# A change to a kernel

A Trainium2 kernel in raw Bass. Each change is traced through the code before it is run; then its result is given, and at the end why.

## The inputs

From the reference program:

~~~python
kernel_name = 'mk_prb_d1_jaxref_r4_e641d0'
_drawn_inputs = setup_inputs
def setup_inputs(seed: int=0):
    np.random.seed(seed)
    _w = jnp.asarray
    def _L0_attn_setup():
        import jax, jax.numpy as jnp
        import numpy as np
        B, S, H, NH = (1, 1024, 256, 16)
        DH = H // NH
        def _split_heads(x):
            b, s, h = x.shape
            return jnp.transpose(x.reshape(b, s, NH, DH), (0, 2, 1, 3))
        key = jax.random.key(seed)
        ks = jax.random.split(key, 9)
        sc = 0.02
        return {'queries': jax.random.normal(ks[0], (B, S, H), jnp.float32), 'keys': jax.random.normal(ks[1], (B, S, H), jnp.float32), 'values': jax.random.normal(ks[2], (B, S, H), jnp.float32), 'Wq_w': jax.random.normal(ks[3], (H, H), jnp.float32) * sc, 'Wq_b': jax.random.normal(ks[4], (H,), jnp.float32) * sc, 'Wk_w': jax.random.normal(ks[5], (H, H), jnp.float32) * sc, 'Wk_b': jax.random.normal(ks[6], (H,), jnp.float32) * sc, 'Wv_w': jax.random.normal(ks[7], (H, H), jnp.float32) * sc, 'Wv_b': jax.random.normal(ks[8], (H,), jnp.float32) * sc}
    _L0_attn_in = _L0_attn_setup()
    def _L0_ffn_setup():
        import jax, jax.numpy as jnp
        import numpy as np
        MAX_VAL = 100.0
        key = jax.random.key(seed)
        k1, k2, k3 = jax.random.split(key, 3)
        B, S, D_IN, D_OUT = (4, 2048, 256, 256)
        x = jax.random.normal(k1, (B, S, D_IN), dtype=jnp.float32)
        weights = jax.random.normal(k2, (D_OUT, D_IN), dtype=jnp.float32)
        scale = jnp.ones((D_OUT,), dtype=jnp.float32)
        bias = jax.random.normal(k3, (D_OUT,), dtype=jnp.float32)
        return {'x': x, 'weights': weights, 'scale': scale, 'bias': bias}
    _L0_ffn_in = _L0_ffn_setup()
    _d = {'L0_attn_queries': _L0_attn_in['queries'], 'L0_attn_keys': _L0_attn_in['keys'], 'L0_attn_values': _L0_attn_in['values'], 'L0_attn_Wq_w': _L0_attn_in['Wq_w'], 'L0_attn_Wq_b': _L0_attn_in['Wq_b'], 'L0_attn_Wk_w': _L0_attn_in['Wk_w'], 'L0_attn_Wk_b': _L0_attn_in['Wk_b'], 'L0_attn_Wv_w': _L0_attn_in['Wv_w'], 'L0_attn_Wv_b': _L0_attn_in['Wv_b'], 'L0_ffn_weights': _L0_ffn_in['weights'], 'L0_ffn_scale': _L0_ffn_in['scale'], 'L0_ffn_bias': _L0_ffn_in['bias']}
    _x0 = _d['L0_attn_queries']
    _d['L0_attn_queries'] = jax.random.normal(jax.random.fold_in(jax.random.key(seed), 1), (16, 1024, 256), dtype=_x0.dtype)
    del _x0
    return _d
def setup_inputs(seed=0):
    import zlib
    import numpy as np
    out = dict(_drawn_inputs(seed))
    spreads = {'L0_ffn_scale': (1.0, 0.2)}
    factors = {'L0_attn_keys': 8.0,
     'L0_attn_values': 8.0,
     'L0_attn_Wq_w': 8.0,
     'L0_attn_Wq_b': 8.0,
     'L0_attn_Wk_w': 8.0,
     'L0_attn_Wk_b': 55.889,
     'L0_attn_Wv_w': 8.0,
     'L0_attn_Wv_b': 64.0}
    for name, (base, spread) in spreads.items():
        noise = np.random.default_rng([zlib.crc32(name.encode()), seed]).standard_normal(out[name].shape)
        drawn = base * np.exp(spread * noise) if base else spread * noise
        out[name] = jnp.asarray(drawn.astype(out[name].dtype))
    for name, factor in factors.items():
        out[name] = (out[name] * factor).astype(out[name].dtype)
    return out
~~~

## The kernel

This version passes the check below. Parts that the changes do not touch are left out, as marked.

~~~python
import itertools
from contextlib import ExitStack
import concourse.bass as bass
from concourse import mybir
FP32 = mybir.dt.float32
BF16 = mybir.dt.bfloat16
FP32R = mybir.dt.float32r
ALU = mybir.AluOpType
ACT = mybir.ActivationFunctionType
AX = mybir.AxisListType
def attention_block(nc: bass.Bass, x, keys_t, values_t, wq_t, bq, wk_t, bk, wv_t, bv, wf_t, scale, bias, out):
    P = 128
    NB, S, H = x.shape
    T = keys_t.shape[1]
    NH = 16
    DH = H // NH
    EPS = 1e-5
    LIMIT = 100.0
    BANK = 512
    IC = H // P
    HALF = NH // 2
    GROUP = 4
    J = H * 4 // S * 4
    NST = S // P
    NTH = T // BANK
    NTC = T // P
    NA = S // BANK
    TERMS = (0, 0, 1)
    KTERMS = (0, 1, 0)
    KS = len(TERMS) * DH
    MROWS = 3
    KM = KS + MROWS
    SIDES = 2
    SIDE = P // SIDES
    PAIRS = HALF // SIDES
    LOADS = SIDES * 2 * len(TERMS) * 16
    QUADS = HALF // GROUP * NA * (NTC // 2)
    UNITS = QUADS * GROUP
    DUOS = UNITS // 2
    TILES = HALF * NST * NTH
    LOWEST = -3.0e38
    EXP_SCALE = float(DH) ** -0.5
    ctx = ExitStack()
    with ctx:
        def sb(name, shape, dt):
            return ctx.enter_context(nc.sbuf_tensor(name, shape, dt))
        def sem(name):
            return ctx.enter_context(nc.semaphore(name))
        recip_dram = nc.dram_tensor("recip", (HALF, S), FP32, kind="Internal").ap()
# ... lines 50 to 54 left out
        kdiff_f = kdiff[:, :, :].bitcast(FP32)
        excess = sb("excess", [P, BANK], FP32)
        vones = sb("vones", [P, NTC, NH, DH, 2], FP32)
        probs = sb("probs", [P, 2 * GROUP, 2 * BANK], FP32)
        parts = sb("parts", [P, 2, S], FP32)
        parts_r = parts[:, :, :].bitcast(FP32R)
        proj = sb("proj", [P, 2, BANK], FP32)
        QUARTERS = P // 32
        QUARTER = S // QUARTERS
        mrows = proj[:, 0, 0:QUARTER]
        ROWS = SIDES * QUARTERS * 16
# ... lines 66 to 69 left out
        xnT_low = sb("xnT_low", [P, NA, IC, BANK], FP32R)
        xnT_high_f = xnT_high[:, :, :, :].bitcast(FP32)
        dense = sb("dense", [P, 2, BANK], FP32)
        base_new = sb("base_new", [P, NA, J * H], FP32)
        base_cur = sb("base_cur", [P, NA, J * H], FP32)
        taken = sb("taken", [P, 2, BANK], FP32)
        fin = sb("fin", [P, 2, S], FP32)
        wq_high = sb("wq_high", [P, IC, H], FP32R)
        wq_low = sb("wq_low", [P, IC, H], FP32R)
        wf_sb = sb("wf_sb", [P, IC, H], FP32R)
        affine = sb("affine", [P, 2, H], FP32)
        sums = sb("sums", [P, HALF * S // P], FP32)
        ident = sb("ident", [P, P], FP32)
        identb = sb("identb", [P, P], BF16)
        mx = sb("mx", [P, 2, NST, HALF, NTH], FP32)
        mneg = sb("mneg", [P, NST, HALF], FP32)
        mrest = sb("mrest", [P, NST, HALF], FP32)
        mcols = sb("mcols", [P, NST, 32], BF16)
        mparts = mcols[:, :, 0:SIDES * MROWS * PAIRS].rearrange("p t (s k i) -> p t s k i", s=SIDES, k=MROWS)
        stats = sb("stats", [P, NA, J, 6], FP32)
        meanvar = sb("meanvar", [P, NA, J, 2], FP32)
        rstd = sb("rstd", [P, NA, J], FP32)
        shift = sb("shift", [P, NA, J], FP32)
        newton = sb("newton", [P, NA, J], FP32)
        varp = sb("varp", [P, NA, J], FP32)
        const = sb("const", [P, 5], FP32)
        bq_sb = sb("bq_sb", [P, 2], FP32)
        bk_sb = sb("bk_sb", [P, 2], FP32)
        C_EPS, C_MHALF, C_3HALF, C_MONE, C_ONE = (const[:, i:i + 1] for i in range(5))
        ones_row = vones[0:1, 0, 0:HALF, :, 1]
        keys_sb = probs[:, 0:2, :]
        vals_sb = probs[:, 2:4, :]
        wk_sb = probs[:, 4, 0:BANK].rearrange("p (c o) -> p c o", c=IC)
        wv_sb = probs[:, 4, BANK:2 * BANK].rearrange("p (c o) -> p c o", c=IC)
        wft_sb = probs[:, 5, 0:BANK].rearrange("p (c o) -> p c o", c=IC)
        sign_sb = probs[:, 5, BANK:2 * BANK].rearrange("p (c o) -> p c o", c=IC)
        wq_sb = probs[:, 6, BANK:2 * BANK].rearrange("p (c o) -> p c o", c=IC)
        key_proj = base_new[:, :, :].rearrange("p o (a t) -> p o a t", a=NTH)
        key_parts = [base_cur[:, :, :], fin[:, :, :]]
        diff_parts = [qstack[1][:, k, :].rearrange("p (o t) -> p o t", o=2) for k in range(2)]
        key_parts_r = [part.bitcast(FP32R) for part in key_parts]
        start_diff = qstack[1][:, PAIRS // 2:, :].rearrange("p i (k t) -> p (i k) t", k=2)
        start_excess = [excess[:, :], probs[:, 4, 0:BANK]]
        scale_row = probs[0:1, 7, 0:H]
        bv_row = probs[0:1, 7, H:2 * H]
        bias_row = probs[0:1, 7, 2 * H:3 * H]
        score_ps = [ctx.enter_context(nc.psum_tensor(f"score_ps{i}", [P, 2 * BANK], FP32)) for i in range(2)]
        value_ps = ctx.enter_context(nc.psum_tensor("value_ps", [P, BANK], FP32))
        RING = 3
        ring = [ctx.enter_context(nc.psum_tensor(f"ring{i}", [P, BANK], FP32)) for i in range(RING)]
        s_id = sem("s_id")
        s_ones = sem("s_ones")
        s_wk = sem("s_wk")
        s_wv = sem("s_wv")
        s_wf = sem("s_wf")
        s_wq = sem("s_wq")
        s_kp = sem("s_kp")
        s_kr = sem("s_kr")
        s_kc = sem("s_kc")
        s_ks = sem("s_ks")
        s_kd = sem("s_kd")
        s_ke = sem("s_ke")
        s_kf = sem("s_kf")
        s_kx = sem("s_kx")
        s_relu = sem("s_relu")
        s_go = sem("s_go")
        s_vp = sem("s_vp")
        s_vr = sem("s_vr")
        s_sc = sem("s_sc")
        s_wh = sem("s_wh")
        s_xs = sem("s_xs")
        s_xh = sem("s_xh")
        s_aff = sem("s_aff")
        s_sg = sem("s_sg")
        s_ws = sem("s_ws")
        s_xin = sem("s_xin")
        s_stats = sem("s_stats")
        s_mv = sem("s_mv")
        s_rc = sem("s_rc")
        s_rstd = sem("s_rstd")
        s_xn = sem("s_xn")
        s_xT = sem("s_xT")
        s_xTc = sem("s_xTc")
        s_q = sem("s_q")
        s_qr = sem("s_qr")
        s_qc = sem("s_qc")
        s_split = sem("s_split")
        s_load = [[sem(f"s_load{i}{g}") for g in range(2)] for i in range(2)]
        s_f = sem("s_f")
        s_dense = sem("s_dense")
        s_clip = sem("s_clip")
        s_nrm = sem("s_nrm")
        s_base = sem("s_base")
        s_badd = sem("s_badd")
        s_bcopy = sem("s_bcopy")
        s_mm = sem("s_mm")
        s_mx = sem("s_mx")
        s_mc = sem("s_mc")
        s_ms = sem("s_ms")
        s_mT = sem("s_mT")
        s_mrow = sem("s_mrow")
        s_rows = [sem(f"s_rows{i}") for i in range(2)]
        s_scores = sem("s_scores")
        s_probs = sem("s_probs")
        s_pv = sem("s_pv")
        s_taken = sem("s_taken")
        s_pack = sem("s_pack")
        s_keep = sem("s_keep")
        s_spread = sem("s_spread")
        s_gather = [sem(f"s_gather{i}") for i in range(2)]
        s_rec = sem("s_rec")
        s_norm = sem("s_norm")
        s_res = sem("s_res")
        s_out = sem("s_out")
        def wait(eng, s, value):
            if not (isinstance(value, int) and value <= 0):
                eng.wait_ge(s, value)
        def quad_of(q):
            return q // (NA * NTC // 2), q // (NTC // 2) % NA, q % (NTC // 2)
        def unit_of(u):
            g, a, tp = quad_of(u // GROUP)
            return 2 * g + u % 2, a, 2 * tp + u % GROUP // 2
        def ring_order(jobs, first):
            return [(*job, (first + n) % RING) for n, job in enumerate(jobs)]
        JOBS = [[("dense", k, None) for k in range(2 * NA)] + [("project", a, 1) for a in range(NA)],
                [("turn", a, None) for a in range(NA)] + [("project", a, 0) for a in range(NA)]]
        JOB_DUOS = [[2, 4, 6, 8, 11, 13], [1, 3, 7, 9]]
        LEAD = 48
        ROWS_DUO = 22
        RECIP_UNIT = 14
        AGGREGATE_DUO = 23
        KEY_JOBS = ring_order([(n % 2, n // 2) for n in range(2 * NTH)], 0)
        VALUE_JOBS = ring_order([(n,) for n in range(NTC // 2)], len(KEY_JOBS))
        SCALE_BANK = (len(KEY_JOBS) + len(VALUE_JOBS)) % RING
        STACKED = SIDES * len(KTERMS) * 16
        assert all(len(j) % 2 == 0 for j in JOBS) and TILES == 4 * DUOS
        assert (TILES - LEAD) // 4 + 1 < ROWS_DUO
        OCTET = [(1, 0, 0), (1, 1, 0), (0, 0, "difference"), (0, 1, 0), (1, 0, 1), (0, 1, 1), (0, 0, 1), (1, 1, 1)]
        STANDS = [(1, 2), (3, 2)]
        assert TILES // 8 * 8 == TILES and LEAD % 8 == 0 and sum(map(sum, STANDS)) == len(OCTET)
        def is_difference(n):
            return OCTET[n % 8][2] == "difference"
        def joins_difference(n):
            return OCTET[n % 8] == (0, 0, 1)
        def differences(n):
            return sum(is_difference(k) for k in range(n + 1))
        def maxima_of(d):
            before, behind = STANDS[d % 2]
            n = LEAD + d // 2 * 8 + d % 2 * sum(STANDS[0])
            return range(n, n + before), range(n + before, n + before + behind)
        def reductions(n):
            return n + 1 - differences(n)
        DIFFS, REDS = differences(TILES - 1), reductions(TILES - 1)
        START = [(0, g, st, i) for g in range(2) for st in range(NST) for i in range(2)]
        FIRST_ROWS = len(START)
        START += [(1, 0, st, i) for st in range(LEAD // 8) for i in range(2)]
        START_DENSE = {5: 2, 9: 3}
        START_ROWS = FIRST_ROWS + 4
        START_STATS = FIRST_ROWS + 5
        assert START_ROWS < len(START)
        def start_plan():
            banks, bank = [], -(1 + SIDES * len(START)) % RING
            for j in range(len(START)):
                at = {}
                for what in ("rows", 0, 1):
                    if what != "rows" or j == START_ROWS:
                        at[what] = bank % RING
                        bank += 1
                banks.append(at)
            assert bank % RING == 0
            return banks
        MORE = SIDES * len(START) - (DIFFS + differences(LEAD - 1))
        def eased(hh, n):
            return hh * DIFFS + differences(n) + MORE
        def made(hh, n):
            return hh * REDS + reductions(n) - MORE
        def duo_job(hh, some, d):
            return JOBS[hh][JOB_DUOS[hh].index(d)] if some and d in JOB_DUOS[hh] else None
        def plan(hh, some, rows_duo):
            duos, tile, bank = [], hh * (UNITS + len(JOBS[0])), 0
            for d in range(DUOS):
                at = {}
                job = duo_job(hh, some, d)
                for what in ("first", "between", "second", "behind"):
                    if {"between": job and job[0] != "dense", "behind": job and job[0] == "dense"}.get(what, True):
                        at[what] = tile % 2
                        tile += 1
                for n in itertools.chain(*maxima_of(d)):
                    at[n] = bank % RING
                    bank += 1
                if d == rows_duo:
                    at["rows"] = bank % RING
                    bank += 1
                duos.append(at)
            assert bank % RING == 0
            return duos
        def place(b, hh, n):
            if n >= TILES:
                if hh == 1 and isinstance(b, int) and b == NB - 1:
                    return None
                b, hh, n = (b, 1, n - TILES) if hh == 0 else (b + 1, 0, n - TILES)
            g, st = divmod(n // 8, NST)
            i, other, th = OCTET[n % 8]
            return b, hh, g ^ other, 2 * g + i, st, th
        def run(eng, half_step):
            half_step(0, 1, True, (0, 0), None, False, True)
            with nc.Fori(1, NB - 1, engines=bass.OrderedEngineSet([eng.engine]), hint_back_edge=True) as b:
                half_step(b, 0, True, (b - 1, 1), (b - 1, 0), True, False)
                half_step(b, 1, True, (b, 0), (b - 1, 1), False, True)
            half_step(NB - 1, 0, True, (NB - 2, 1), (NB - 2, 0), False, False)
            half_step(NB - 1, 1, True, (NB - 1, 0), (NB - 2, 1), False, False)
            half_step(NB, 0, False, (NB - 1, 1), (NB - 1, 0), False, False)
            half_step(NB, 1, False, None, (NB - 1, 1), False, False)
        block = ctx.enter_context(nc.Block())
        @block.sync
        def _(sp):
            def load_x(b):
                sp.dma_start(xin[:, :, :, :], x[b].rearrange("(a p j) c -> p a j c", p=P, j=J)).then_inc(s_xin, 16)
            def stack_keys(oc, th, landed):
                keys = slice(th * BANK, (th + 1) * BANK)
                for side in range(SIDES):
                    for r, term in enumerate(KTERMS):
                        row = side * SIDE + r * DH
                        sp.dma_start(kstack_f[row:row + DH, oc * PAIRS:(oc + 1) * PAIRS, keys],
                                     key_parts[term][side * SIDE:(side + 1) * SIDE, oc, keys]).then_inc(landed, 16)
            def stack_start_differences():
                for side in range(SIDES):
                    for r, term in enumerate(KTERMS):
                        row = side * SIDE + r * DH
                        sp.dma_start(start_diff[row:row + DH, :, :].bitcast(FP32),
                                     diff_parts[term].bitcast(FP32)[side * SIDE:(side + 1) * SIDE, 0, :]
                                     ).then_inc(s_kd, 16)
            def stack_lead_differences():
                for pair in range(2):
                    for side in range(SIDES):
                        for r, term in enumerate(KTERMS):
                            row = side * SIDE + r * DH
                            sp.dma_start(start_diff[row:row + DH, pair, :].bitcast(FP32),
                                         diff_parts[term].bitcast(FP32)[side * SIDE + pair:(side + 1) * SIDE:PAIRS, 1, :]
                                         ).then_inc(s_ke, 16)
            def stack_differences():
                for side in range(SIDES):
                    for r, term in enumerate(KTERMS):
                        row = side * SIDE + r * DH
                        sp.dma_start(kdiff_f[row:row + DH, :, :],
                                     diff_parts[term].bitcast(FP32)[side * (SIDE + 2):(side + 1) * SIDE:PAIRS, :, :]
                                     ).then_inc(s_kf, 16)
            def fixed(value):
                return value if isinstance(value, int) else sp.to_reg(value)
            def pack_sums(b, hh):
                first, second = fixed((b * 4 + hh * 2 + 2) * 32), fixed((b * 4 + hh * 2 + 2) * 32)
                sp.wait_ge(s_gather[0], first)
                sp.wait_ge(s_gather[1], second)
                sp.dma_start(sums[:, :], fin[0:P:DH, 1, :]).then_inc(s_pack, 16)
            def spread_reciprocals(b, hh):
                sp.wait_ge(s_rec, b * 2 + hh + 1)
                sp.dma_start(recip_dram.rearrange("h (c s) -> (h c) s", s=HALF * S // P), sums[:, :]).then_inc(s_keep, 16)
                sp.wait_ge(s_keep, (b * 2 + hh + 1) * 16)
                sp.dma_start(fin[:, 1, :], recip_dram.unsqueeze(1).broadcast_to([HALF, DH, S])).then_inc(s_spread, 16)
            def load_queries(b, hh, g):
                for side in range(SIDES):
                    for pair in (2 * g, 2 * g + 1):
                        for r, term in enumerate(TERMS):
                            row = side * SIDE + r * DH
                            sp.dma_start(qstack_f[hh][row:row + DH, pair, :],
                                         parts[side * SIDE + pair:(side + 1) * SIDE:PAIRS, term, :]
                                         ).then_inc(s_load[hh][g], 16)
            def gather(b, hh, a):
                before, now = fixed((b * 2 + hh) * 16), fixed(b * 8 + hh * 4 + a + 1)
                if a == 0:
                    wait(sp, s_out, before)
                sp.wait_ge(s_taken, now)
                g = a // NA
                for side in range(SIDES):
                    row = side * SIDE + g * 2 * DH
                    sp.dma_start(fin[row:row + 2 * DH, :, (a % NA) * BANK:(a % NA + 1) * BANK],
                                 taken[side * SIDE:(side + 1) * SIDE, a % 2, :]).then_inc(s_gather[a % 2], 16)
            def load_rows(b, hh):
                sp.wait_ge(s_mrow, b * 2 + hh + 1)
                for side in range(SIDES):
                    for quarter in range(QUARTERS):
                        row = quarter * 32 + side * MROWS * PAIRS
                        sp.dma_start(qstack_f[hh][side * SIDE + KS:side * SIDE + KM, :, quarter * QUARTER:(quarter + 1) * QUARTER],
                                     mrows[row:row + MROWS * PAIRS, :]).then_inc(s_rows[hh], 16)
# ... lines 354 to 375 left out
            for oc in range(2):
                stack_keys(oc, 0, s_kf)
            sp.wait_ge(s_mm, 2 * SIDES * (FIRST_ROWS // 2))
            stack_lead_differences()
            sp.wait_ge(s_kd, 2 * STACKED)
# ... lines 381 to 386 left out
            load_rows(0, 0)
            sp.wait_ge(s_mm, 2 * SIDES * len(START))
            def scored(b, hh, units):
                now = fixed((b * 2 + hh) * UNITS + units)
                sp.wait_ge(s_scores, now)
            def half_step(b, hh, now, att, last, prep, ahead):
                if now:
                    if last:
# ... lines 395 to 399 left out
                if last:
                    spread_reciprocals(*last)
                if prep:
                    sp.wait_ge(s_badd, b * 4 + 4)
                    load_x(b + 1)
                if last:
# ... lines 406 to 408 left out
                    sp.dma_start(result, fin[:, 1, :]).then_inc(s_out, 16)
                if now and hh == 1:
                    sp.wait_ge(s_badd, b * 4 + 4)
                    sp.dma_start(base_cur[:, :, :], base_new[:, :, :]).then_inc(s_bcopy, 16)
                if att:
                    gather(*att, 0)
                if now and hh == 0:
                    sp.wait_ge(s_split, b * 4 + 4)
                    if att:
# ... lines 418 to 432 left out
        def _(pe):
            users, tile_users = {}, {}
            def taken_over(held, b, n, user):
                if n in held:
                    s, per, k, shift = held[n]
                    wait(pe, s, (b + shift) * per + k)
                held[n] = user
            def next_batch():
                for held in (users, tile_users):
                    for n, (s, per, k, shift) in held.items():
                        held[n] = (s, per, k, shift - 1)
            def bank(b, n, s, per, k, shift=0):
                taken_over(users, b, n, (s, per, k, shift))
                return ring[n]
            def tile(b, n, s, per, k, shift=0):
                taken_over(tile_users, b, n, (s, per, k, shift))
                return value_ps if n is None else score_ps[n]
            def scores(b, hh, att, u, to):
                pair, a, tc = unit_of(u)
# ... lines 452 to 461 left out
            def weigh(b, hh, q, c):
                g, a, tp = quad_of(q)
                if c == 0:
                    pe.wait_ge(s_probs, b * 2 * UNITS + hh * UNITS + GROUP * (q + 1))
                    if tp == 0:
                        wait(pe, s_taken, b * 8 + hh * 4 + q // 4)
                for h4 in range(GROUP):
                    side, j = h4 // 2, h4 % 2
                    mm = pe.matmul(value_ps[h4 * 32:(h4 + 1) * 32, :],
                                   vones[:, 2 * tp + c, hh * HALF + side * PAIRS + 2 * g + j, :, :],
                                   probs[:, q % 2 * GROUP + c * 2 + j, side * BANK:(side + 1) * BANK],
                                   start=(tp == 0 and c == 0), stop=(tp == NTC // 2 - 1 and c == 1))
                if c == 1:
                    mm.then_inc(s_pv, 1)
            def maxima(b, hh, n, at):
                where = place(b, hh, n)
                if where is None:
                    return
                nb, nh, side, pair, st, th = where
                if n % (TILES // 2) == 0:
                    pe.wait_ge(s_load[nh][pair // 2], nb * LOADS + LOADS)
# ... lines 483 to 486 left out
                else:
                    ps = bank(b, at[n], s_mx, 2 * REDS, made(hh, n))
                    keys = kstack[rows, nh * PAIRS + pair, th * BANK:(th + 1) * BANK]
                pe.matmul(ps[:, :], qstack[nh][rows, pair, st * P:(st + 1) * P], keys,
                          start=True, stop=True).then_inc(s_mm, 1)
            def turn_maxima(b, hh, to):
                pe.wait_ge(s_ms, b * 2 + hh + 1)
                ps = bank(b, to, s_mrow, 2, hh + 1)
                for part in range(QUARTER // P):
                    for quarter in range(QUARTERS):
                        mm = pe.matmul(ps[quarter * 32:(quarter + 1) * 32, part * P:(part + 1) * P],
                                       mcols[:, quarter * (QUARTER // P) + part, :], identb[:, :], start=True, stop=True)
                mm.then_inc(s_mT, 1)
# ... lines 500 to 533 left out
            def project_keys(n):
                a, oc, to = KEY_JOBS[n]
                ps = bank(-1, to, s_kr, 0, n + 1)
                for ic in range(IC):
                    mm = pe.matmul(ps[:, :], wk_sb[:, ic, oc * P:(oc + 1) * P],
                                   keys_sb[:, ic, a * BANK:(a + 1) * BANK],
                                   start=(ic == 0), stop=(ic == IC - 1))
                mm.then_inc(s_kp, 1)
            def project_values(n, to):
                ps = bank(0, to, s_vr, 0, n + 1)
                for i in range(2):
                    tc = 2 * n + i
                    dst = ps[:, i * H:(i + 1) * H]
                    pe.matmul(dst, ones_row, bv_row, start=True, stop=False)
                    for ic in range(IC):
                        mm = pe.matmul(dst, vals_sb[:, ic, tc * P:(tc + 1) * P], wv_sb[:, ic, :],
                                       start=False, stop=(ic == IC - 1))
                mm.then_inc(s_vp, 1)
            def start_maxima(j, at):
                hh, g, st, i = START[j]
                pair = 2 * g + i
                if j in (0, FIRST_ROWS // 2, FIRST_ROWS):
                    pe.wait_ge(s_load[hh][g], LOADS)
                queries = [qstack[hh][side * SIDE:side * SIDE + KS, pair, st * P:(st + 1) * P] for side in range(SIDES)]
                for side in range(SIDES):
                    rows = slice(side * SIDE, side * SIDE + KS)
                    if j > 1:
                        pe.wait_ge(s_relu, 2 * (j - 2) + side + 1)
                    pe.matmul(score_ps[j % 2][:, side * BANK:(side + 1) * BANK], queries[side],
                              start_diff[rows, pair, :], start=True, stop=True).then_inc(s_mm, 1)
                for side in range(SIDES):
                    rows = slice(side * SIDE, side * SIDE + KS)
                    ps = bank(0, at[side], s_mx, 0, 2 * j + side + 1)
                    pe.matmul(ps[:, :], queries[side], kstack[rows, hh * PAIRS + pair, BANK:2 * BANK],
                              start=True, stop=True).then_inc(s_mm, 1)
# ... lines 569 to 597 left out
            for j, at in enumerate(start_plan()):
                if j == FIRST_ROWS:
                    pe.wait_ge(s_ke, 3 * STACKED)
                if j in START_DENSE:
                    do_job(0, 0, "dense", START_DENSE[j], None, None)
                if j == START_ROWS:
                    turn_maxima(0, 0, at["rows"])
                start_maxima(j, at)
            for j in range(len(START) - 2, len(START)):
                tile_users[j % 2] = s_relu, 0, 2 * (j + 1), 0
            pe.wait_ge(s_dense, 4)
            pe.wait_ge(s_kf, 3 * STACKED)
            def half_step(b, hh, now, att, last, prep, ahead):
                if hh == 0:
                    next_batch()
                some = ahead or (now and hh == 0)
                for d, at in enumerate(plan(hh, some, ROWS_DUO)):
                    job = duo_job(hh, some, d)
                    before, behind = maxima_of(d)
# ... lines 617 to 629 left out
                    if now:
                        for n in behind:
                            maxima(b, hh, n, at)
                        if d == ROWS_DUO:
                            turn_maxima(b, hh, at["rows"])
            run(pe, half_step)
        @block.scalar
        def _(act):
            def exponentials(b, hh, u, src):
                q = u // GROUP
                if u % GROUP == 0:
                    wait(act, s_pv, b * 2 * QUADS + hh * QUADS + q - 1)
                act.wait_ge(s_scores, b * 2 * UNITS + hh * UNITS + u + 1)
                nc.scalar.activation(probs[:, q % 2 * GROUP + u % GROUP, :], score_ps[src][:, :],
                                     ACT.Exp, scale=EXP_SCALE).then_inc(s_probs, 1)
            def take(b, hh, a):
                wait(act, s_gather[a % 2], (b * 4 + hh * 2 + a // 2) * 32)
                act.wait_ge(s_pv, b * 2 * QUADS + hh * QUADS + 4 * a + 4)
                nc.scalar.activation(taken[:, a % 2, :], value_ps[:, :], ACT.Copy).then_inc(s_taken, 1)
            def take_difference(b, hh, n, at):
                if place(b, hh, n) is None:
                    return
                before = n - OCTET.index((0, 0, "difference")) - len(OCTET) + OCTET.index((0, 0, 1))
                wait(act, s_mx, b * 2 * REDS + made(hh, before))
                act.wait_ge(s_mm, b * 2 * TILES + hh * TILES + n + 1)
                nc.scalar.activation(excess[:, :], ring[at[n]][:, :], ACT.Relu).then_inc(s_relu, 1)
            def take_rows(b, hh, ahead, src):
                wait(act, s_split, b * 4 + (6 if ahead else 4))
                wait(act, s_rows[1 - hh], (b + hh) * ROWS)
                act.wait_ge(s_mT, b * 2 + hh + 1)
                nc.scalar.activation(mrows, ring[src][:, 0:QUARTER], ACT.Copy).then_inc(s_mrow, 1)
            def take_job(b, hh, kind, k, oc, src):
                nb = b + hh
                if kind == "turn":
                    if k == 0:
                        wait(act, s_split, nb * 4)
                        wait(act, s_rows[0], nb * ROWS)
                        wait(act, s_rows[1], b * ROWS)
                    else:
                        act.wait_ge(s_xs, nb * NA + 1)
                    act.wait_ge(s_xT, nb * NA + k + 1)
                    nc.scalar.activation(turned[:, :, :], score_ps[src][:, :].rearrange("p (c s) -> p c s", c=IC),
                                         ACT.Copy).then_inc(s_xTc, 1)
                elif kind == "project":
                    if oc == 0:
                        act.wait_ge(s_xs, (nb + 1) * NA)
                    else:
                        wait(act, s_rows[1], b * ROWS)
                    act.wait_ge(s_q, nb * 4 + oc * 2 + k + 1)
                    nc.scalar.activation(proj[:, k, :], score_ps[src][:, 0:BANK], ACT.Relu,
                                         bias=bq_sb[:, oc:oc + 1]).then_inc(s_qr, 1)
                else:
                    wait(act, s_badd, nb * 4 + k - 1)
                    act.wait_ge(s_f, nb * 4 + k + 1)
                    ps = value_ps if src is None else score_ps[src]
                    nc.scalar.activation(dense[:, k % 2, :], ps[:, 0:BANK], ACT.Copy).then_inc(s_dense, 1)
            def take_keys(n):
                a, oc, src = KEY_JOBS[n]
                act.wait_ge(s_kp, n + 1)
                nc.scalar.activation(key_proj[:, oc, a, :], ring[src][:, :], ACT.Relu,
                                     bias=bk_sb[:, oc:oc + 1]).then_inc(s_kr, 1)
            def take_values(n, src):
                act.wait_ge(s_vp, n + 1)
                nc.scalar.activation(vones[:, 2 * n:2 * n + 2, :, :, 0],
                                     ring[src][:, :].rearrange("p (i h d) -> p i h d", i=2, d=DH),
                                     ACT.Relu).then_inc(s_vr, 1)
            def take_start_differences(j):
                for side in range(SIDES):
                    wait(act, s_mx, 2 * (j - 1) + side + 1)
                    act.wait_ge(s_mm, 2 * SIDES * j + side + 1)
                    nc.scalar.activation(start_excess[side], score_ps[j % 2][:, side * BANK:(side + 1) * BANK],
                                         ACT.Relu).then_inc(s_relu, 1)
            act.wait_ge(s_wk, 48)
            for n in range(2):
                take_keys(n)
            for k in range(NA):
                take_job(-1, 1, "turn", k, None, k)
            for n in range(2, 4):
                take_keys(n)
            for n, src in VALUE_JOBS[:1]:
                take_values(n, src)
            act.wait_ge(s_wq, 32)
            for a in range(NA):
                take_job(-1, 1, "project", a, 0, a)
            act.wait_ge(s_split, 2)
            for a in range(NA):
                take_job(0, 0, "project", a, 1, a)
            for n, src in VALUE_JOBS[1:]:
                take_values(n, src)
            for k in range(2):
                take_job(0, 0, "dense", k, None, (None, 1)[k])
            for j, at in enumerate(start_plan()):
                if j in START_DENSE:
                    take_job(0, 0, "dense", START_DENSE[j], None, None)
                if j == START_ROWS:
                    take_rows(0, 0, False, at["rows"])
                take_start_differences(j)
            def half_step(b, hh, now, att, last, prep, ahead):
                some = ahead or (now and hh == 0)
                for d, at in enumerate(plan(hh, some, ROWS_DUO)):
                    job = duo_job(hh, some, d)
                    if att:
                        exponentials(*att, 2 * d, at["first"])
                    if "between" in at:
                        take_job(b, hh, *job, at["between"])
                    if att:
                        exponentials(*att, 2 * d + 1, at["second"])
                    if "behind" in at:
                        take_job(b, hh, *job, at["behind"])
                    for n in itertools.chain(*maxima_of(d)):
                        if now and is_difference(n):
                            take_difference(b, hh, n, at)
                    if last and d == 1:
                        take(*last, 3)
                    if att and d % 8 == 1 and d > 1:
                        take(*att, d // 8 - 1)
                    if now and d == ROWS_DUO:
                        take_rows(b, hh, ahead, at["rows"])
            run(act, half_step)
        @block.vector
        def _(dve):
            def join(second, over, most):
                dve.sem_inc(s_go, 1)
                nc.vector.tensor_tensor_reduce(out=over, in0=second, in1=over, op0=ALU.add, op1=ALU.max, scale=1.0,
                                               scalar=LOWEST, accum_out=most).then_inc(s_mx, 1)
            def join_start(j, at):
                hh, g, st, i = START[j]
                for side in range(SIDES):
                    h = side * PAIRS + 2 * g + i
                    dve.wait_ge(s_mm, 2 * SIDES * j + SIDES + side + 1)
                    dve.wait_ge(s_relu, 2 * j + side + 1)
                    join(ring[at[side]][:, :], start_excess[side], mx[:, hh, st, h, 1:2])
            def reduce_bank(b, hh, n, at):
                where = place(b, hh, n)
                if where is None or is_difference(n):
                    return
                mh, side, pair, st, th = where[1:]
                h = side * PAIRS + pair
                most = mx[:, mh, st, h, th:th + 1]
                src = ring[at[n]]
                dve.wait_ge(s_mm, b * 2 * TILES + hh * TILES + n + 1)
                if joins_difference(n):
                    dve.wait_ge(s_relu, b * 2 * DIFFS + eased(hh, n))
                    join(src[:, :], excess[:, :], most)
                else:
                    nc.vector.tensor_reduce(most, src[:, :], AX.X, ALU.max).then_inc(s_mx, 1)
            def split_maxima(b, hh, k, all_made):
                step = b * 8 + hh * 4
                whole, rest = (m[:, :, :].rearrange("p t (s i) -> p t s i", s=SIDES) for m in (mneg, mrest))
                term = [mparts[:, :, :, k, :] for k in range(MROWS)]
                if k == 0:
                    dve.wait_ge(s_mx, all_made)
                    nc.vector.tensor_reduce(mneg[:, :, :], mx[:, hh, :, :, :], AX.X, ALU.max, negate=True).then_inc(s_mc, 1)
                    return
                dve.wait_ge(s_mc, step + k)
                if k == 1:
                    wait(dve, s_mT, b * 2 + hh)
                    nc.vector.tensor_copy(term[0], whole).then_inc(s_mc, 1)
                elif k == 2:
                    nc.vector.tensor_tensor(rest, whole, term[0], ALU.subtract).then_inc(s_mc, 1)
                elif k == 3:
                    nc.vector.tensor_copy(term[1], rest).then_inc(s_mc, 1)
                else:
                    nc.vector.tensor_tensor(term[2], rest, term[1], ALU.subtract).then_inc(s_ms, 1)
            def statistics(b, a, j):
                if (a, j) == (0, 0):
                    dve.wait_ge(s_xin, (b + 1) * 16 + 16)
                nc.vector.bn_stats(stats[:, a, j, :], xin[:, a, j, :]).then_inc(s_stats, 1)
            def aggregate(a, j):
                nc.vector.bn_aggr(meanvar[:, a, j, :], stats[:, a, j, :]).then_inc(s_mv, 1)
            def reciprocals(b, hh):
                dve.wait_ge(s_pack, (b * 2 + hh + 1) * 16)
                nc.vector.reciprocal(sums[:, :], sums[:, :]).then_inc(s_rec, 1)
            def split_keys(oc):
# ... lines 804 to 816 left out
            def normalise_first(a):
                dve.wait_ge(s_rstd, 1)
                for j in range(J):
                    ins = nc.vector.tensor_scalar(xn[:, a, j, :], xin[:, a, j, :], rstd[:, a, j:j + 1],
                                                  shift[:, a, j:j + 1], ALU.mult, ALU.add)
                ins.then_inc(s_xn, 1)
            def split_first_turned(a):
                dve.wait_ge(s_xTc, a + 1)
                nc.vector.tensor_copy(xnT_high[:, a, :, :], turned[:, :, :]).then_inc(s_xh, 1)
                dve.wait_ge(s_xh, a + 1)
                nc.vector.tensor_tensor(xnT_low[:, a, :, :], turned[:, :, :], xnT_high_f[:, a, :, :],
                                        ALU.subtract).then_inc(s_xs, 1)
            def split_first_queries(a):
                cols = slice(a * BANK, (a + 1) * BANK)
                dve.wait_ge(s_qr, a + 1)
                nc.vector.tensor_copy(parts_r[:, 0, cols], proj[:, a, :]).then_inc(s_qc, 1)
                dve.wait_ge(s_qc, a + 1)
                nc.vector.tensor_tensor(parts_r[:, 1, cols], proj[:, a, :], parts[:, 0, cols],
                                        ALU.subtract).then_inc(s_split, 1)
            nc.vector.memset(kstack_f[:, 0:PAIRS, :], 1.0).then_inc(s_ones, 1)
            nc.vector.memset(mx[:, :, :, :, :], LOWEST).then_inc(s_ones, 1)
            nc.vector.memset(mcols[:, :, :], 0.0).then_inc(s_ones, 1)
            ROW_TILES = [(a, j) for a in range(NA) for j in range(J)]
            for a, j in ROW_TILES:
                statistics(-1, a, j)
            dve.wait_ge(s_stats, len(ROW_TILES))
            for a, j in ROW_TILES:
                aggregate(a, j)
            dve.wait_ge(s_wq, 32)
            nc.vector.tensor_copy(wq_high[:, :, :], wq_sb).then_inc(s_wh, 1)
            dve.wait_ge(s_wh, 1)
            nc.vector.tensor_tensor(wq_low[:, :, :], wq_sb, wq_high[:, :, :].bitcast(FP32),
                                    ALU.subtract).then_inc(s_wh, 1)
            for a in range(NA):
                normalise_first(a)
            split_keys(0)
            for a in range(NA):
                split_first_turned(a)
            dve.wait_ge(s_wf, 48)
            nc.vector.tensor_scalar(sign_sb, wft_sb, 0.0, 2.0, ALU.is_ge, ALU.mult).then_inc(s_sg, 1)
            dve.wait_ge(s_sg, 1)
            nc.vector.tensor_scalar(wf_sb[:, :, :], sign_sb, 1.0, None, ALU.subtract).then_inc(s_sg, 1)
            for a in range(NA):
                split_first_queries(a)
            split_keys(1)
            dve.wait_ge(s_sc, 1)
            nc.vector.tensor_copy(affine[:, :, :], ring[SCALE_BANK][:, :].rearrange("p (k c) -> p k c", c=H)
                                  ).then_inc(s_ws, 1)
            dve.wait_ge(s_ones, 4)
            for j, at in enumerate(start_plan()):
                join_start(j, at)
                if FIRST_ROWS <= j < FIRST_ROWS + MROWS:
                    for k in range(5)[2 * (j - FIRST_ROWS):2 * (j - FIRST_ROWS) + 2]:
                        split_maxima(0, 0, k, SIDES * FIRST_ROWS)
                if START_STATS <= j < START_STATS + 4:
                    for a, i in ROW_TILES[2 * (j - START_STATS):2 * (j - START_STATS) + 2]:
                        statistics(0, a, i)
                if j == START_STATS + 4:
                    dve.wait_ge(s_stats, 2 * len(ROW_TILES))
                    for a, i in ROW_TILES:
                        aggregate(a, i)
            def half_step(b, hh, now, att, last, prep, ahead):
                for d, at in enumerate(plan(hh, False, ROWS_DUO)):
                    if prep and d == AGGREGATE_DUO:
                        dve.wait_ge(s_stats, (b + 2) * 8)
                    if now:
                        for n in itertools.chain(*maxima_of(d)):
                            reduce_bank(b, hh, n, at)
                            if n >= TILES and not is_difference(n) and reductions(n - TILES) <= 5:
                                split_maxima(b, hh, reductions(n - TILES) - 1,
                                             b * 2 * REDS + made(hh, TILES - 1))
                    if last and d == RECIP_UNIT // 2:
                        reciprocals(*last)
                    if prep and AGGREGATE_DUO - 8 <= d < AGGREGATE_DUO:
                        statistics(b, *ROW_TILES[d - AGGREGATE_DUO + 8])
                    if prep and AGGREGATE_DUO <= d < AGGREGATE_DUO + 4:
                        for a, j in ROW_TILES[2 * (d - AGGREGATE_DUO):2 * (d - AGGREGATE_DUO) + 2]:
                            aggregate(a, j)
            run(dve, half_step)
        @block.gpsimd
        def _(pool):
            def tt(dst, in0, in1, op):
                return nc.gpsimd.tensor_tensor(dst, in0, in1, op)
            ones_row512 = C_ONE.broadcast_to([P, BANK])
            ones_block = C_ONE.broadcast_to([P, 2 * BANK]).rearrange("p (o s) -> p o s", o=2)
            def root(b):
                step = (b + 1) * 8
                small = [c.broadcast_to([P, NA * J]).rearrange("p (a j) -> p a j", a=NA)
                         for c in (C_EPS, C_MHALF, C_3HALF, C_MONE)]
                eps, mhalf, threehalf, mone = small
                r, m = rstd[:, :, :], shift[:, :, :]
                pool.wait_ge(s_mv, (b + 2) * 8)
                tt(varp[:, :, :], meanvar[:, :, :, 1], eps, ALU.add).then_inc(s_rc, 1)
                pool.wait_ge(s_rc, step + 1)
                tt(r, varp[:, :, :], mhalf, ALU.pow).then_inc(s_rc, 1)
                pool.wait_ge(s_rc, step + 2)
                tt(newton[:, :, :], r, r, ALU.mult).then_inc(s_rc, 1)
                pool.wait_ge(s_rc, step + 3)
                tt(newton[:, :, :], newton[:, :, :], varp[:, :, :], ALU.mult).then_inc(s_rc, 1)
                pool.wait_ge(s_rc, step + 4)
                tt(newton[:, :, :], newton[:, :, :], mhalf, ALU.mult).then_inc(s_rc, 1)
                pool.wait_ge(s_rc, step + 5)
                tt(newton[:, :, :], newton[:, :, :], threehalf, ALU.add).then_inc(s_rc, 1)
                pool.wait_ge(s_rc, step + 6)
                tt(r, r, newton[:, :, :], ALU.mult).then_inc(s_rc, 1)
                pool.wait_ge(s_rc, step + 7)
                tt(m, meanvar[:, :, :, 0], mone, ALU.mult).then_inc(s_rc, 1)
                pool.wait_ge(s_rc, step + 8)
                tt(m, m, r, ALU.mult).then_inc(s_rstd, 1)
            def normalise(b, a):
                if a == 0:
                    pool.wait_ge(s_base, (b + 1) * NA)
                pool.wait_ge(s_rstd, b + 2)
                tt(xn[:, a, 0, :], xin[:, a, 0, :], rstd[:, a, 0:1].broadcast_to([P, H]), ALU.mult).then_inc(s_nrm, 1)
                pool.wait_ge(s_nrm, b * NA + a + 1)
                tt(xn[:, a, 0, :], xn[:, a, 0, :], shift[:, a, 0:1].broadcast_to([P, H]), ALU.add)
                for j in range(1, J):
                    ins = nc.gpsimd.tensor_scalar(xn[:, a, j, :], xin[:, a, j, :], rstd[:, a, j:j + 1],
                                                  shift[:, a, j:j + 1], ALU.mult, ALU.add)
                ins.then_inc(s_xn, 1)
            def add_rows(a):
                rows = xin[:, a, :, :].rearrange("p j c -> p (j c)")
                tt(rows, rows, xn[:, a, :, :].rearrange("p j c -> p (j c)"), ALU.add).then_inc(s_base, 1)
            def split_turned(b, a):
                if a == 0:
                    wait(pool, s_f, (b + 1) * 4)
                    wait(pool, s_q, (b + 1) * 4)
                pool.wait_ge(s_xTc, (b + 1) * NA + a + 1)
                tt(xnT_high[:, a, :, :], turned[:, :, :], ones_block, ALU.mult).then_inc(s_xh, 1)
                pool.wait_ge(s_xh, (b + 1) * NA + a + 1)
                tt(xnT_low[:, a, :, :], turned[:, :, :], xnT_high_f[:, a, :, :], ALU.subtract).then_inc(s_xs, 1)
                add_rows(a)
            def split_queries(nb, oc, a):
                n = nb * 4 + oc * 2 + a
                if a == 0:
                    for g in range(2):
                        wait(pool, s_load[1 - oc][g], (nb + oc) * LOADS)
                cols = slice(a * BANK, (a + 1) * BANK)
                pool.wait_ge(s_qr, n + 1)
                tt(parts_r[:, 0, cols], proj[:, a, :], ones_row512, ALU.mult).then_inc(s_qc, 1)
                pool.wait_ge(s_qc, n + 1)
                tt(parts_r[:, 1, cols], proj[:, a, :], parts[:, 0, cols], ALU.subtract).then_inc(s_split, 1)
            def base(b):
# ... lines 960 to 964 left out
                def scaled(k):
                    d = parts_of_base[k][0].rearrange("p (j c) -> p j c", c=H)
                    pool.wait_ge(s_dense, whole + k + 1)
                    if k > 0:
                        pool.wait_ge(s_aff, whole * 2 + 2 * k)
                    tt(d, d, scale, ALU.mult).then_inc(s_aff, 1)
                def shifted(k):
                    d = parts_of_base[k][0].rearrange("p (j c) -> p j c", c=H)
                    pool.wait_ge(s_aff, whole * 2 + 2 * k + 1)
                    tt(d, d, bias, ALU.add).then_inc(s_aff, 1)
                def clipped(k):
                    d = parts_of_base[k][0]
                    nc.gpsimd.tensor_scalar(d, d, LIMIT, -LIMIT, ALU.min, ALU.max).then_inc(s_clip, 1)
                def summed(k):
                    d, part, rows = parts_of_base[k]
                    pool.wait_ge(s_clip, whole + k + 1)
                    tt(part, rows, d, ALU.add).then_inc(s_badd, 1)
                wait(pool, s_bcopy, b * 16)
                pool.wait_ge(s_base, (b + 1) * NA)
                scaled(0)
# ... lines 985 to 994 left out
            def finish(b, hh):
                pool.wait_ge(s_spread, (b * 2 + hh + 1) * 16)
                tt(fin[:, 0, :], fin[:, 0, :], fin[:, 1, :], ALU.mult).then_inc(s_norm, 1)
                pool.wait_ge(s_norm, b * 2 + hh + 1)
                pool.wait_ge(s_bcopy, b * 16 + 16)
                tt(fin[:, 1, :].rearrange("p (a q j) -> p a q j", a=NA, j=J),
                   base_cur[:, hh, :].rearrange("p (a q j) -> p a q j", a=NA, j=J),
                   fin[:, 0, :].rearrange("p (a j q) -> p a q j", a=NA, j=J), ALU.add).then_inc(s_res, 1)
# ... lines 1003 to 1023 left out
            for a in range(NA):
                normalise(0, a)
            def half_step(b, hh, now, att, last, prep, ahead):
                if now and hh == 0:
                    base(b)
                if ahead:
                    for a in range(NA):
                        split_turned(b, a)
                if last:
                    finish(*last)
                if now and hh == 0:
                    for a in range(NA):
                        split_queries(b, 1, a)
                if prep:
                    root(b)
                    for a in range(NA):
# ... lines 1040 to 1044 left out
def kernel(**inputs):
# ... lines 1046 to 1048 left out
    def head_order(a):
        return a.reshape(4, 4, 16, *a.shape[1:]).swapaxes(1, 2).reshape(a.shape)
# ... lines 1051 to 1067 left out
    args = [nc.dram_tensor(k, v.shape, mybir.dt.from_np(v.dtype), kind="ExternalInput").ap() for k, v in arrays.items()]
    out = nc.dram_tensor("out", g["attn_queries"].shape, FP32, kind="ExternalOutput").ap()
# ... lines 1070 to 1072 left out
~~~

## The check

Each version is built for the chip and then run in the instruction-level simulator with its race detector on. The run must end, and the outputs must be finite and agree with the reference within bounds. A version can fail by a data race, a semaphore race, a deadlock, NaN or inf, wrong values, a read of memory that it has not written, or a refusal by the build. The simulator fills memory that was never written with NaN and refuses most reads of bytes that still belong to an earlier tile.

## Change 1, to the kernel above

~~~diff
--- before.py
+++ after.py
@@ -109,7 +109,7 @@
         diff_parts = [qstack[1][:, k, :].rearrange("p (o t) -> p o t", o=2) for k in range(2)]
         key_parts_r = [part.bitcast(FP32R) for part in key_parts]
         start_diff = qstack[1][:, PAIRS // 2:, :].rearrange("p i (k t) -> p (i k) t", k=2)
-        start_excess = [excess[:, :], probs[:, 4, 0:BANK]]
+        start_excess = [[excess[:, :], probs[:, 4, 0:BANK]], [probs[:, 5, k * BANK:(k + 1) * BANK] for k in range(2)]]
         scale_row = probs[0:1, 7, 0:H]
         bv_row = probs[0:1, 7, H:2 * H]
         bias_row = probs[0:1, 7, 2 * H:3 * H]
@@ -194,10 +194,11 @@
         JOBS = [[("dense", k, None) for k in range(2 * NA)] + [("project", a, 1) for a in range(NA)],
                 [("turn", a, None) for a in range(NA)] + [("project", a, 0) for a in range(NA)]]
         JOB_DUOS = [[2, 4, 6, 8, 11, 13], [1, 3, 7, 9]]
-        LEAD = 48
-        ROWS_DUO = 22
+        LEAD = 32
+        ROWS_DUO = 26
         RECIP_UNIT = 14
         AGGREGATE_DUO = 23
+        STATS_DUOS, STATS_AHEAD = (15, 17, 19, 21), (3, 6)
         KEY_JOBS = ring_order([(n % 2, n // 2) for n in range(2 * NTH)], 0)
         VALUE_JOBS = ring_order([(n,) for n in range(NTC // 2)], len(KEY_JOBS))
         SCALE_BANK = (len(KEY_JOBS) + len(VALUE_JOBS)) % RING
@@ -225,8 +226,8 @@
         START += [(1, 0, st, i) for st in range(LEAD // 8) for i in range(2)]
         START_DENSE = {5: 2, 9: 3}
         START_ROWS = FIRST_ROWS + 4
-        START_STATS = FIRST_ROWS + 5
-        assert START_ROWS < len(START)
+        START_STATS = FIRST_ROWS + 3
+        assert max(START_ROWS, START_STATS + 4) < len(START)
         def start_plan():
             banks, bank = [], -(1 + SIDES * len(START)) % RING
             for j in range(len(START)):
@@ -695,9 +696,9 @@
                                      ACT.Relu).then_inc(s_vr, 1)
             def take_start_differences(j):
                 for side in range(SIDES):
-                    wait(act, s_mx, 2 * (j - 1) + side + 1)
+                    wait(act, s_mx, 2 * (j - 2) + side + 1)
                     act.wait_ge(s_mm, 2 * SIDES * j + side + 1)
-                    nc.scalar.activation(start_excess[side], score_ps[j % 2][:, side * BANK:(side + 1) * BANK],
+                    nc.scalar.activation(start_excess[j % 2][side], score_ps[j % 2][:, side * BANK:(side + 1) * BANK],
                                          ACT.Relu).then_inc(s_relu, 1)
             act.wait_ge(s_wk, 48)
             for n in range(2):
@@ -758,7 +759,7 @@
                     h = side * PAIRS + 2 * g + i
                     dve.wait_ge(s_mm, 2 * SIDES * j + SIDES + side + 1)
                     dve.wait_ge(s_relu, 2 * j + side + 1)
-                    join(ring[at[side]][:, :], start_excess[side], mx[:, hh, st, h, 1:2])
+                    join(ring[at[side]][:, :], start_excess[j % 2][side], mx[:, hh, st, h, 1:2])
             def reduce_bank(b, hh, n, at):
                 where = place(b, hh, n)
                 if where is None or is_difference(n):
@@ -881,14 +882,14 @@
                         dve.wait_ge(s_stats, (b + 2) * 8)
                     if now:
                         for n in itertools.chain(*maxima_of(d)):
+                            if prep and d in STATS_DUOS and n % 8 in STATS_AHEAD:
+                                statistics(b, *ROW_TILES[2 * STATS_DUOS.index(d) + STATS_AHEAD.index(n % 8)])
                             reduce_bank(b, hh, n, at)
                             if n >= TILES and not is_difference(n) and reductions(n - TILES) <= 5:
                                 split_maxima(b, hh, reductions(n - TILES) - 1,
                                              b * 2 * REDS + made(hh, TILES - 1))
                     if last and d == RECIP_UNIT // 2:
                         reciprocals(*last)
-                    if prep and AGGREGATE_DUO - 8 <= d < AGGREGATE_DUO:
-                        statistics(b, *ROW_TILES[d - AGGREGATE_DUO + 8])
                     if prep and AGGREGATE_DUO <= d < AGGREGATE_DUO + 4:
                         for a, j in ROW_TILES[2 * (d - AGGREGATE_DUO):2 * (d - AGGREGATE_DUO) + 2]:
                             aggregate(a, j)
~~~

### Trace

1. The hunks in order.
 - `start_excess` becomes two pairs: `excess`, `probs[:,4,0:512]` for even j; `probs[:,5,0:512]`, `probs[:,5,512:1024]` for odd j.
 - `LEAD` 48→32, `ROWS_DUO` 22→26, new `STATS_DUOS`, `STATS_AHEAD`.
 - `START_STATS` = FIRST_ROWS+3, new assert.
 - `take_start_differences`: the wait on `s_mx` moves back one j; the destination is indexed by j%2.
 - `join_start`: same index.
 - Vector `half_step`: `statistics` moves from duos 15..22 into the maxima loop of duos 15, 17, 19, 21.

2. Constants. S=1024, T=1024 (keys (1,1024,256)), NST=8, NTH=2, HALF=8, NA=2, NTC=8, J=4, PAIRS=4. QUADS=2·2·4=16, UNITS=64, DUOS=32, TILES=128=4·32. START: 2·8·2=32 entries, FIRST_ROWS=32, plus LEAD//8=4 → 4·2=8, so len=40 (was 44). START_ROWS=36, START_STATS=35. Assert max(36,39)<40 holds. LEAD%8=0. `(TILES-LEAD)//4+1 < ROWS_DUO`: 96//4+1=25<26 holds (before: 21<22).

3. Bank parity. `start_plan`: bank starts at -(1+80)%3. Python precedence gives (-(81))%3=0. Total banks 80+1=81, 81%3=0, assert holds. Before: 89, -89%3=1, 1+89=90, fine. The start bank is now 0. The jobs before it end at: KEY_JOBS 4, VALUE_JOBS 4, SCALE_BANK = 8%3=2. With start bank 0, the first start banks are 0,1,2; before they were 1,2,0. Is the SCALE_BANK ring read protected? `bank()` waits for whatever user is recorded, and `users` holds the scale user if the left-out code used `bank`. The Vector engine copies `affine` before any `join_start`, and `bank(0, at[side], s_mx...)` waits on the previous user's record. Bank 0 was last used by value job at 6%3=0, bank 1 by 7%3=1; both are recorded under s_vr by `project_values`. The scale bank's user is in left-out lines, called like the others.

4. `plan`: bank count per half step: TILES maxima in duos 0..31. maxima_of(31): n=LEAD+15·8+3.. = 155..159, 128 tiles, plus one rows = 129, 129%3=0. The offset is unchanged. The first half step starts at bank 0, matching the start plan's end.

5. MORE = 2·40-(DIFFS+differences(31)). DIFFS=128/8·2=32; differences(31)=8. MORE=40. Relu count at start: 80. `eased(0,n)` for n=32+k: 32·0+differences(n)+40. For n=34 (first difference of octet 4) differences=9, eased... The relu counter after this difference is 80+1=81. eased gives 9+40=49? DIFFS+differences(LEAD-1)=40, 80-40=40; 9+40=49. That disagrees with 81. Resolve: `is_difference` has n%8 in {2,3}, so differences(31)=8 and the relu before main loop is 80. The formula as printed uses MORE = SIDES·len(START)-(DIFFS+differences(LEAD-1)). hh=0 in the first `half_step` call: run begins `half_step(0, 1, ...)`, so b=0, hh=1. eased(1,34)=32+9+40=81. Matches.

6. made(1,n): REDS=128-32=96. reductions(31)=32-8=24. s_mx at start: join per side: 80. made(1,32)=96+25-40=81. Matches: 96+24-40=80 joins. Before: 88-(32+12)=44; REDS+reductions(47)=96+36=132, less 44 = 88. The identity holds for both because START covers 4 tiles... each octet yields 2 differences and 6 reductions; 2·40=80 fits.

7. Do the s_mm counts agree? Start: 4 matmuls per j, 160 in all. Main: b·256+hh·128+n+1 with b=0,hh=1,n=32 → 128+33=161. Matches. SP waits use `2*SIDES*len(START)`=160.

8. Coverage of hh=1 maxima. START second part covers hh=1,g=0,st 0..3,i 0,1, both sides, through `mx[:,hh,st,h,1:2]`. The tiles n=0..31 of hh=1: octets 0..3, g=0, st=0..3, OCTET covering sides 1,0, pairs 0,1. g=divmod(n//8,8) → g 0, st 0..3. `join_start` covers sides 0 and 1 for pair 2g+i. Main starts at n=32, st=4. The start maxima for th: difference plus th1 is max over both. Complete. `mx` was set to LOWEST. With LEAD=32, half_step (b,hh) handles n=32..159, place for n≥128 moves to the next. n<LEAD of the next head half: 128..159, 4 octets. Good.

9. kdiff and keys: `stack_lead_differences` fills start_diff pairs 0,1 for hh=1. `start_diff` occupies qstack[1][:,2:,...]; `maxima` hh=1 with pair 2 uses qstack[1] pairs 2,3, loaded for g=1. The load of qstack[1] g=1 must wait until start matmuls are done: SP waits `s_mm ≥ 2*SIDES*len(START)`, 160. In tile terms, the first g=1 tile of hh=1 is n=64, waiting s_load[1][1]. Distance now 32 tiles instead of 16; fine.

10. `start_excess` in probs 5. Who else uses probs[:,5]? `wft_sb` (5,0:512) and `sign_sb` (5,512:1024). The readers: Vector's `sign_sb` from `wft_sb`, then `wf_sb` from `sign_sb`, s_sg=1 and 2. ScalarE writes `probs[:,5,0:512]` first at j=1. Does ScalarE wait for Vector's reading of `sign_sb`? Relu at j=1 waits s_mx ≥ 2·(−1)+1=-1 side 0, 0 side 1: both skipped; then s_mm ≥ 5, 6. s_mm 5 is PE's fifth start matmul, after j=0's matmuls; those waited `s_load[0][0]` LOADS, whose DMAs read `parts`, which come from split_first_queries or Pool splits, after the Vector sign ops on the queue. Also the ScalarE `act.wait_ge(s_split, 2)` precedes: s_split increments 1,2 come from Vector's `split_first_queries`, which follows both sign ops; Vector's second sign op waits s_sg≥1, but its own completion, s_sg=2, is not awaited by s_split. In-order completion: Vector queues are strict FIFO, and split instructions wait on s_qc; the simulator may treat completion separately. PE's dense job needs `wf_sb` ready, presumably waiting s_sg 2 in left-out do_job; ScalarE takes dense k=0,1 via s_f before the start loop: `take_job(0,0,"dense",k)` waits s_f ≥ 1. PE's dense matmul reads `wf_sb`, written by the sign op, so the ordering must exist there. That closes for `sign_sb` and `wft_sb`.

11. Does anything else use row 5? In the first `half_step`, `exponentials` writes probs[:, 5] at unit u=1 of quad 1 (q%2·4+1): rows 4..7 for q=1. Unit 5 writes probs row 5; unit 4 writes row 4, previously read by joins. Exponentials row 5, u=5, on ScalarE; last reader of row 5 is join at j=39 on Vector. What orders ScalarE after that? u=5 is at duo 2. Before it ScalarE executes the differences of duos 0 and 1: `take_difference` at d=0: maxima_of(0): n 32; 33,34. n=34: before = 34-2-8+6=30; made(1,30)=96+reductions(30)-40. reductions(30)=31-8=23, so 79, i.e. the wait is s_mx≥79, which covers side 0 of j=39 only? n=35 in duo 1: before = 31, hmm: 35-2-8+6=31, made=80. So s_mx≥80 is reached by n=35 on ScalarE in duo 1 (maxima_of(1): 35..39).

12. Correct pairing: at n=34 ScalarE writes `excess`. Its last start reader: `start_excess[0][0]`, j=38 side 0, s_mx 77. The wait of 79 covers it. u=4 at duo 2 writes row 4, read at j=38 side 1 (78): covered. u=5 row 5 both halves, last read j=39 sides 0,1 (79, 80): covered by the wait at n=35 in duo 1, before duo 2's u=5. Closed. For duo order: duo 2 `first` is u=4, after duo 1's loop.

13. Rotating waits at start: j writes start_excess[j%2][side], earlier reader join j-2 side, s_mx = 2(j-2)+side+1. `join` also writes `over` in place, same completion. The waits on `s_mx` and `s_relu` keep it. Bank wait of PE: unchanged. s_mx is incremented by Vector alone.

14. Row 4's other residents: `wk_sb`, `wv_sb`, unchanged. `join` runs `s_relu ≥ 2j+side+1`, fine. s_relu is only from ScalarE. Row 5's writes by DMA for `wft_sb`: Vector waits s_wf 48 and reads it, so landed.

15. Split of maxima (0,0): in start at j 32,33,34 with k=0..4: threshold SIDES·32=64. s_ms at j=34; turn_maxima at 36, ordering kept. In half steps: n≥128, non-difference, reductions(n-128)≤5: n=128 (1),129 (2),132 (3),133 (4),134 (5). Their k=0 waits s_mx ≥ made(hh,127): Vector has issued all. n=134 lies at which duo? n-32=102, 12 octets=96, remainder 6: d=25 (second STAND half). ROWS_DUO=26 `turn_maxima` after s_ms; good, plus ring slot order: PE issues turn at duo 26 end. The Pool and Vector wait nothing on rows early.

16. mx overwrites: `mx[:,hh]` for n≥128 writes mx of the other half; k=0 reads mx[hh]. For (b,1) place moves to (b+1,0). mx[0] of the next written from n=128 of hh=1, read long ago. Same-engine order through Vector's waits on `s_mx` and `s_mc`; unchanged in kind. `split_maxima` WAR on mneg unchanged.

17. Rows timing with the consumer. `scores` for (hh) of next half step needs s_rows; load_rows issues after s_mrow. On SP the position of `load_rows` in `half_step` is left out; if it stands after items that need later events it could matter, but duo 26 is still in the same half step. Pool's base etc. and `take_rows` waits: s_split ≥ b·4+6 when ahead, i.e. project a of `JOBS`[1] at duos 7, 9; fine. It waits because `mrows` is `proj[:,0,0:256]`. Does any project job follow? Duos 11, 13 hold oc=1; next half jobs wait s_rows. PE's turn of `mcols` fine.

18. Queries availability: n≥128 at duo 24: `pe.wait_ge(s_load[nh][0])` at n=128; n%64==0. Previously n=128 at duo 20. Later is safer. The reuse of qstack: loads of qstack[1-hh] g=0 and g=1 must wait till their last maxima and scores uses; those waits are on SP `scored` in left-out lines. n=64 is at duo 8 (32/4) where before duo 4; the load g=1 of qstack[hh] may overwrite? LEAD-dependent left-out waits cannot be seen.

19. n=64 uses s_load[hh][1] b·LOADS+LOADS, fine.

20. `statistics` placement: duo 15 covers odd STANDS, (3,2): n = 32+7·8+3=91..95; n%8 3..7, containing 3 and 6. Duos 17, 19, 21 likewise. Index 2·k+{0,1} → 0..7, all eight ROW_TILES, once. s_stats then (b+2)·8 at duo 23: initial 8, START 8 (=16 for b=0), prep at b=... `prep` b=1 → (3)·8=24. Matches. Wait s_xin sits at (0,0) on duo 15, as before at duo 15. At start: stats at j 35..38, aggregate at j=39, which is <40, so it runs. Before: 37..40, 41.

21. xin hazard at start: `statistics(0,..)` waits s_xin 32; the load of x[1] is issued by SP after `s_badd`/left-out condition. At j=35 Vector may wait for that while PE needs Vector's joins. SP's load: left-out lines 381-386 may include load_x(1) after s_badd. s_badd needs the Pool's base, which needs s_dense up to 4, whose dense jobs are at j=5 and 9. Before j=35: no dependency on later j visible. SP lines before: `s_mm ≥ 64` then lead differences, `s_kd` wait, then left-out, then load_rows(0,0) waiting s_mrow at j=36. If load_x precedes load_rows it is satisfiable. Take the printed order: `load_rows(0,0)`, then only the s_mm wait of len(START), then run. A load_x after load_rows could only be in the half_step; first half step has prep False for (0,1), so load x[1] must be issued in the start, in lines before load_rows. It therefore does not depend on s_mrow. Does it depend on s_mm of some j beyond 35? PE can run ahead two j's only. The left-out lines 381-386 come after s_mm≥64, and their waits are likely s_badd; unseen.

22. PE/ACT rows at j=36: turn needs s_ms from j=34 on Vector; Vector at j=35 needs statistics with x loaded, independent. PE at j=36 waits `bank` users s_mx from j≤35, fine.

23. `plan` for Vector uses plan(hh, False, ROWS_DUO), ring slots the same for both. Tile parity start `hh*(UNITS+len(JOBS[0]))` unaffected. Start tile_users set for j=38,39: keys 0 and 1, s_relu 78 and 80. 2·(j+1) fine.

24. Weighing. All counters, banks and buffers checked agree. The riskiest new access is ScalarE's Relu at j=1 into `probs[:, 5, :]` over `wft_sb` and `sign_sb`; the dense path and `s_split` order it. The end of that buffer's use is closed by `wait(act, s_mx, b * 2 * REDS + made(hh, before))` at n=35. Residual risk sits in left-out SP waits tied to `LEAD`. A pass is forecast.

Verdict before the run: it passes the check (chance of passing: 77 in 100).

### Result

The version passed the check.

## Why change 1 passed

A near version deadlocked:

~~~text
DeadlockException: Deadlock detected!
simulate(): machine quiescent with 21 timeline(s) still parked — deadlock:
  core 0 I-1057: parked on SemWait { wait: SyncWait { sync_type: semaphore, id: 130, ant_name: Some("s_xn"), wait_mode: sem_ge_imm, wait_value: Some(3), wait_reg: None }, receive_overhead_ns: 12 }
  core 0 I-184: parked on SemWait { wait: SyncWait { sync_type: semaphore, id: 159, ant_name: Some("s_taken"), wait_mode: sem_ge_imm, wait_value: Some(1), wait_reg: None }, receive_overhead_ns: 0 }
[cut]
~~~

From that version to this one:

~~~diff
--- before.py
+++ after.py
@@ -227,6 +227,6 @@
         START_DENSE = {5: 2, 9: 3}
         START_ROWS = FIRST_ROWS + 4
-        START_STATS = FIRST_ROWS + 5
-        assert START_ROWS < len(START)
+        START_STATS = FIRST_ROWS + 3
+        assert max(START_ROWS, START_STATS + 4) < len(START)
         def start_plan():
             banks, bank = [], -(1 + SIDES * len(START)) % RING
~~~

The easiest thing to break was the start schedule. With `LEAD` at 32, START has 32 + 8 = 40 entries, so j ends at 39. Vector issues the second batch's statistics at `START_STATS` through `START_STATS + 3`, and the aggregates only at `if j == START_STATS + 4:`.

`START_STATS = FIRST_ROWS + 3` gives 35: eight `bn_stats` at j = 35 to 38 and eight `bn_aggr` at j = 39. The new assert requires max(36, 39) < 40.

The near version kept `FIRST_ROWS + 5` = 37. Statistics then ran only at j = 37, 38, 39, six tiles, and the aggregates needed j = 41, which never comes. `s_mv` stayed at 8, while `root(0)` needs `pool.wait_ge(s_mv, (b + 2) * 8)` = 16. Pool stopped at that wait, so `s_rstd` stayed at 1, `normalise(0, 0)`, which needs 2, could not run, and `s_xn` stopped at 2. The message shows a wait for `s_xn` at 3, likely PE's turn job; the parked wait for `s_taken` at 1 is likely downstream. The old assert checked only `START_ROWS` = 36. In the earlier passing kernel START had 44 entries, which protected j = 41.

The deciding rule comes from the code: the trigger index must be below `len(START)`. The message fits it, though its printed part shows no wait for `s_mv`; the passing repair, which moves only this index and its assert, bears it out.

On a chip. No chip run of this version is shown, and a pass in the simulator leaves that open.

The trace in hindsight. The forecast was right. Step 20 decided it: "aggregate at j=39, which is <40, so it runs".

Step 5 is false: "`is_difference` has n%8 in {2,3}". `OCTET[3]` is `(0, 1, 0)`, so only n%8 = 2; DIFFS = 16, differences(31) = 4, MORE = 60. Step 6's "reductions(31)=32-8=24" is 28, and REDS is 112. Its "each octet yields 2 differences and 6 reductions" should be 1 and 7, and step 11's "reductions(30)=31-8=23" is 27. The results 81, 79 and 88 still hold.

Step 11's "reached by n=35 on ScalarE", reused by steps 12 and 24, is false: n=35 has no `take_difference`. Row 5 is closed by n=34: its matmul takes ring 2 after `s_mx` 80, and ScalarE waits for that matmul.

Step 15's "129 (2),132 (3),133 (4),134 (5)" should be 129, 131, 132, 133.

Steps 10, 18 and 21 leaned on left-out lines; the result settles those doubts for the simulator.

To carry over. When a change shortens an unrolled start loop, check every action keyed to an exact index, such as `if j == START_STATS + 4:`, against the new length, and follow the semaphore it should raise to its first waiter.
